# A change to a kernel

A Trainium2 kernel in raw Bass. Each change is traced through the code before it is run; then its result is given, and at the end why.

## The inputs

From the reference program:

~~~python
kernel_name = 'mk_cond_seq_d2_seqx_r4_29cc88'
~~~

The reference program's inputs, by name, type and shape:

~~~text
x: float32 [2, 1024, 288]
cond_1152: float32 [2, 288]
L0_cond_P: float32 [288, 64]
L0_cond_W: float32 [2016, 288]
L0_cond_b: float32 [2016]
L1_cond_qkv_w: float32 [288, 864]
L1_cond_qkv_b: float32 [864]
L1_cond_proj_w: float32 [288, 288]
L1_cond_proj_b: float32 [288]
L1_cond_fc1_w: float32 [288, 1152]
L1_cond_fc1_b: float32 [1152]
L1_cond_fc2_w: float32 [1152, 288]
L1_cond_fc2_b: float32 [288]
L1_cond_ada_w: float32 [288, 1728]
L1_cond_ada_b: float32 [1728]
~~~

## The kernel

This version passes the check below. Parts that the changes do not touch are left out, as marked.

~~~python
from contextlib import ExitStack
import concourse.bass as bass
from concourse import mybir
F32 = mybir.dt.float32
F16 = mybir.dt.float16
ALU = mybir.AluOpType
ACT = mybir.ActivationFunctionType
AX = mybir.AxisListType
B, T, D = 2, 1024, 288
R = 64
H, DH = 16, 18
MLP = 4 * D
P = 128
NT = B * T // P
CH = 512
NCH = B * T // CH
TPC = CH // P
# ... lines 18 to 23 left out
FINE = 64.0
EPS = 1e-6
def build(nc, x, c, pmat, wskew, bskew, qkv_w, qkv_b, proj_w, proj_b, fc1_w, fc1_b, fc2_w, fc2_b, ada_w, ada_b, out):
    with ExitStack() as ctx:
        def sb(name, shape, dt=F32):
            return ctx.enter_context(nc.sbuf_tensor(name, shape, dt))
        def sem(name):
            return ctx.enter_context(nc.semaphore(name))
        psum = ctx.enter_context(nc.psum_tensor("psum", [P, 8, 512], F32))
        bank = [psum[:, i, :] for i in range(8)]
        X = sb("X", [P, NT, D])
        big = sb("big", [P, 22528])
        WL = big[0:WROWS, 0:WTILES * D].rearrange("p (t n) -> p t n", t=WTILES)
        o = WTILES * D
        ZT = big[:, 0:T]
        ROT = big[:, T:T + D]
        AD = big[:, T + D:T + 3 * D].rearrange("p (g n) -> p g n", g=2)
        ADA = big[:, o:o + 18 * D].rearrange("p (b n) -> p b n", b=3)
        o += 18 * D
        SWP = big[:, o:o + 3 * D].rearrange("p (b n) -> p b n", b=3)
        o += 3 * D
        SW1 = big[:, o:o + 12 * D].rearrange("p (b n) -> p b n", b=3)
        o += 12 * D
        SCB = big[0:WROWS, o:o + 2 * D].rearrange("p (b n) -> p b n", b=B)
        o += 6 * D
        SB2 = big[0:1, o:o + D]
        assert o + D <= 22528 - 3 * B * T
        XT = big[:, 22528 - 3 * B * T:22528].rearrange("p (b t) -> p b t", b=3)
        stage = sb("stage", [P, 18 * D])
# ... lines 53 to 55 left out
        WQ = sb("WQ", [P, 5, 3 * D], F16)
        WP = sb("WP", [P, 5, D], F16)
        W1 = sb("W1", [P, 5, MLP], F16)
        W2 = sb("W2", [P, 2, NF, D], F16)
        B2 = sb("B2", [1, 2, D], F16)
        GATE = sb("GATE", [P, 2, B, D])
        MOD = sb("MOD", [P, 4, 3, B])
        ident = sb("ident", [P, P])
        ones = sb("ones", [P, P])
        scratch = sb("scratch", [P, 9320])
        used = [0]
        def part(rows, *dims):
# ... lines 68 to 70 left out
            a = scratch[0:rows, used[0]:used[0] + n]
# ... lines 72 to 77 left out
        VR = part(WROWS, 2, B, WTILES)
# ... lines 79 to 81 left out
        lowrow = sb("lowrow", [P, 1])
# ... lines 83 to 86 left out
        CT = part(P, 3, B)
        SC = part(P, 3, 3, B)
# ... lines 89 to 100 left out
        UP = part(R, B, R)
# ... lines 102 to 107 left out
        assert used[0] <= o
        GATEB = scratch[0:1, o:o + 2 * D].rearrange("p (g n) -> p g n", g=2)
        SC32 = scratch[:, o + 2 * D:o + 2 * D + 96].rearrange("p (b n) -> p b n", b=3)
        ST = sb("ST", [P, 2, 8, NT])
        MV = sb("MV", [P, 2, NT, 2])
        BN = sb("BN", [P, 2, 6])
        FOUR = sb("FOUR", [1, P], F16)
# ... lines 115 to 127 stand in the diff
        o += 5 * CH
        QS = scratch[:, o:o + 4 * CH].bitcast(F16).rearrange("p (a s n) -> p a s n", a=4, s=2)
        assert o + 4 * CH <= 4 * 2112
# ... lines 131 to 137 stand in the diff
        GT = [big[:, 0:NF * CH].bitcast(F16).rearrange("p (s f n) -> p s f n", s=2, f=NF),
              big[:, NF * CH:2 * NF * CH].bitcast(F16).rearrange("p (s f n) -> p s f n", s=2, f=NF)]
        G32 = big[:, 2 * NF * CH:2 * NF * CH + 2 * CH].rearrange("p (a n) -> p a n", a=2)
        YT = big[:, 2 * (NF + 1) * CH:2 * (NF + 1) * CH + 6 * D].rearrange("p (a n) -> p a n", a=6)
        vd = nc.dram_tensor("skew_entries", [B, NSKEW], F32, kind="Internal").ap()
        qkd = nc.dram_tensor("qkv_halves", [2, NCH, 3 * D, CH], F16, kind="Internal").ap()
        in_p, in_c, in_w, in_br, in_ada, in_adab = (sem(n) for n in ("in_p", "in_c", "in_w", "in_br", "in_ada", "in_adab"))
# ... lines 145 to 173 left out
        att_rows = [sem(f"att_rows{i}") for i in range(2)]
        qk_in = [sem(f"qk_in{i}") for i in range(NCH)]
        v_in = [sem(f"v_in{i}") for i in range(NCH)]
        max_in = [sem(f"max_in{i}") for i in range(NCH)]
        mx_ready, mx_used, mx_half = sem("mx_ready"), sem("mx_used"), sem("mx_half")
        s_ready, exp_done = sem("s_ready"), sem("exp_done")
        vg_psum, vg_ready, pv_ready, o_sum, o_norm = (sem(n) for n in ("vg_psum", "vg_ready", "pv_ready", "o_sum", "o_norm"))
# ... lines 181 to 185 left out
        vg_clear, ot_ready, o_turned = sem("vg_clear"), sem("ot_ready"), sem("o_turned")
        PIV = [bank[0], bank[1]]
        AROW = [bank[2], bank[5]]
        FILL = [bank[3], bank[4]]
        EXPM = bank[6]
        MISC = bank[7]
# ... lines 192 to 200 left out
        for n, w in enumerate(work[:FG]):
            pieces += [(n, p_) for p_ in range({"P'": 2, "mod": 1}.get(w, 4 if w[0] == "a" else 6 if w[1] == 3 else 4))]
# ... lines 203 to 208 left out
        EXP_AT = 43
        NEXP = 3 + SQUARINGS
        LAG = 2
        assert FIRST + len(pieces) // PER < R + LAG and EXP_AT + NEXP + 2 < R + LAG
        TURN1_AT = 4
        TURN_AT = 2
        def modulated(n):
# ... lines 216 to 238 stand in the diff
        block = ctx.enter_context(nc.Block())
        @block.sync
        def _(sp):
            for b, (r0, n) in enumerate(BLK):
                sp.dma_start(PS[0:n, b, :], pmat[r0:r0 + n, :]).then_inc(in_p, 16)
            sp.wait_ge(ct_clear, 1)
            for b, (r0, n) in enumerate(BLK):
                sp.dma_start(CT[0:n, b, :], c[:, r0:r0 + n].rearrange("b p -> p b"), allow_slow_non_contiguous=True).then_inc(in_c, 16)
            sp.dma_start(WL, wskew.rearrange("(p t) n -> p t n", p=WROWS)).then_inc(in_w, 16)
            for i in (0, 2, 1, 3):
                b, a = divmod(TPC * i, 8)
                sp.dma_start(X[:, TPC * i:TPC * i + TPC, :], x[b].rearrange("(p a) d -> p a d", a=8)[:, a:a + TPC, :]).then_inc(in_x[i], 16)
            sp.dma_start(BR, bskew.rearrange("(p t) -> p t", p=WROWS)).then_inc(in_br, 16)
            def staged(w, bias, dst, s_):
                sp.dma_start(dst[:, 0:2, :], w[0:2 * P, :].rearrange("(b p) n -> p b n", p=P)).then_inc(s_, 16)
                for g in range(3):
                    sp.dma_start(dst[32 * g:32 * g + 32, 2, :], w[2 * P:D, :]).then_inc(s_, 16)
                for g in range(2):
                    sp.dma_start(dst[96 + g:97 + g, 2, :], bias.rearrange("(a n) -> a n", a=1)).then_inc(s_, 16)
            staged(qkv_w, qkv_b, SWQ, in_wq)
            sp.dma_start(ADAB[:, :], ada_b.rearrange("(a n) -> a n", a=1)).then_inc(in_adab, 16)
            sp.dma_start(GATEB[:, :, :], ada_b.rearrange("(a g v n) -> a g v n", a=1, g=2, v=3)[:, :, 2, :]).then_inc(in_adab, 16)
            for b, (r0, n) in enumerate(BLK):
                sp.dma_start(ADA[0:n, b, :], ada_w[r0:r0 + n, :]).then_inc(in_ada, 16)
            sp.wait_ge(v_all, 1)
            sp.dma_start(vd.rearrange("b (p t) -> p b t", p=WROWS), VR[:, 1]).then_inc(v_out_done, 16)
            sp.wait_ge(v_out_done, 16)
            sp.wait_ge(up_clear, 1)
            for i in range(0, R - 1, 2):
                at, rows = i * (2 * R - 1 - i) // 2, min(2, R - 1 - i)
                src = bass.AP(tensor=vd.tensor, offset=vd.offset + at, ap=[[R - 2 - i, rows], [NSKEW, B], [1, R - 1 - i]])
                sp.dma_start(UP[i:i + rows, :, i + 1:R], src, allow_slow_non_contiguous=True).then_inc(up_in, 16)
            sp.dma_start(SW2, fc2_w.rearrange("(b p) n -> p b n", p=P)).then_inc(in_w2, 16)
            sp.dma_start(SB2[:, :], fc2_b.rearrange("(a n) -> a n", a=1)).then_inc(in_w2, 16)
            staged(proj_w, proj_b, SWP, in_wp)
            staged(fc1_w, fc1_b, SW1, in_w1)
            def halves_out(n):
                for m, (f0, k) in enumerate(MT):
                    idx = NQ * n + m
                    sp.wait_ge(qk_low, idx + 1)
                    sp.dma_start(qkd[:, n, f0:f0 + k, :].rearrange("c f n -> f c n"), QS[0:k, idx % 4, :, :]).then_inc(qk_out[idx % 4], 16)
                for j in range(4):
                    sp.wait_ge(qk_out[j], 16 * len(range(j, NQ * (n + 1), 4)))
            def rows_in(dst, r, n, half, w, s_):
                sp.dma_start(dst[r:r + DH, :].rearrange("p (h c) -> p h c", h=H),
                             qkd[half, n, D * w:D * w + D, :].rearrange("(h d) c -> d h c", h=H)).then_inc(s_, 16)
            def qk_rows(n):
                for w, halves in ((0, (0, 1, 0)), (1, (0, 0, 1))):
                    for c_, half in enumerate(halves):
                        rows_in(QKT[n // 2][:, w, :], R * (n % 2) + DH * c_, n, half, w, qk_in[n])
            def v_rows(n):
                for half in range(2):
                    rows_in(VT, R * (n % 2) + DH * half, n, half, 2, v_in[n])
            def const_rows(n):
                r = R * (n % 2) + HALVES
                for w, k, src in ((0, 8, MASKQ), (1, 9, MASKK)):
                    sp.dma_start(QKT[n // 2][r:r + k, w, :].rearrange("p (h c) -> p h c", h=H),
                                 src.unsqueeze(1).broadcast_to([k, H, CH])).then_inc(att_rows[n // 2], 16)
            def max_row(n):
                sp.wait_ge(mx_half, n + 1)
                r = R * (n % 2) + MROWS
                sp.dma_start(QKT[n // 2][r:r + 1, 0, :].rearrange("p (j u) -> p j u", j=P), MR[:, n, :]).then_inc(max_in[n], 16)
            sp.wait_ge(att_const, 1)
            sp.wait_ge(fill_done, FG)
# ... lines 303 to 305 left out
            qk_rows(0)
            halves_out(1)
            qk_rows(1)
            sp.wait_ge(weights, 8)
            v_rows(0)
            const_rows(2)
            const_rows(3)
# ... lines 313 to 327 stand in the diff
                sp.dma_start(out[t // 8].rearrange("(p a) d -> p a d", a=8)[:, t % 8, :], YT[:, t % 6, :]).then_inc(y_out[t % 6], 16)
            for j in range(6):
                sp.wait_ge(y_out[j], 16 * len(range(j, NT, 6)))
        @block.gpsimd
        def _(pool):
            steps = [0]
            def chain(ins):
# ... lines 335 to 338 left out
            chain(pool.memset(ident[:, :], 0.0))
            chain(pool.memset(below[:, :], -1.0))
            chain(pool.affine_select(out=ident[:, :], in_=ident[:, :], compare_op=ALU.not_equal, fill=1.0, base=0,
# ... lines 342 to 346 left out
            pool.tensor_copy(G[:, R:2 * R], ident[0:R, 0:R]).then_inc(consts, 1)
            pool.wait_ge(consts, 1)
            chain(pool.tensor_scalar(TWO[:, :], ident[:, :], 2.0, None, ALU.mult))
            chain(pool.tensor_scalar(NEGI[:, :], ident[0:R, 0:R], -1.0, None, ALU.mult))
            pool.memset(UP[:, :, :], 0.0).then_inc(up_clear, 1)
            for g in range(2):
                for h in range(2):
                    chain(pool.tensor_copy(II[R * g:R * g + R, R * h:R * h + R], ident[R * g:R * g + R, R * g:R * g + R]))
# ... lines 355 to 360 left out
            chain(pool.tensor_copy(SELV[:, :], ident[:, 0:DH]))
            for j in (DH, R, R + DH):
                chain(pool.tensor_tensor(SELV[:, :], SELV[:, :], ident[:, j:j + DH], ALU.add))
            chain(pool.memset(FOUR[:, :], FINE))
            for src, dst, n, s_ in ((SWQ, WQ, 3 * D, in_wq), (SWP, WP, D, in_wp), (SW1, W1, MLP, in_w1)):
                pool.wait_ge(s_, 96)
                chain(pool.tensor_scalar(src[:, 0:2, :], src[:, 0:2, :], FINE, None, ALU.mult))
# ... lines 368 to 370 left out
                chain(pool.tensor_scalar(src[r, 2, :], src[r, 2, :], FINE, None, ALU.mult))
                chain(pool.tensor_copy(dst[r, 4, :], src[r, 2, :]))
                chain(pool.tensor_scalar(dst[r, 4, :], dst[r, 4, :], lowrow[r, :], None, ALU.mult))
                pool.tensor_tensor(dst[r, 4, :], src[r, 2, :], dst[r, 4, :], ALU.add).then_inc(weights, 1)
            pool.wait_ge(in_w2, 32)
            chain(pool.tensor_scalar(SW2, SW2, FINE, None, ALU.mult))
            chain(pool.tensor_copy(W2[:, 0], SW2))
            pool.tensor_tensor(W2[:, 1], SW2, W2[:, 0], ALU.subtract).then_inc(weights, 1)
            chain(pool.tensor_scalar(SB2[:, :], SB2[:, :], FINE, None, ALU.mult))
            chain(pool.tensor_copy(B2[:, 0], SB2[:, :]))
            pool.tensor_tensor(B2[:, 1], SB2[:, :], B2[:, 0], ALU.subtract).then_inc(weights, 1)
            chain(pool.memset(MASKK, MROW))
# ... lines 383 to 387 left out
            for t in range(NT):
                pool.wait_ge(proj_mul, t + 1)
                pool.tensor_tensor(X[:, t, :], X[:, t, :], YT[:, t % 6, :], ALU.add).then_inc(x_mid, 1)
        @block.tensor
        def _(pe):
# ... lines 393 to 397 left out
            def filler(n, p_):
# ... lines 399 to 401 left out
                if work[n] == "P'":
                    for b, (r0, k) in enumerate(BLK):
                        mm = pe.matmul(f[R * p_:R * p_ + R, r0:r0 + k], PS[0:k, b, :], ident[0:k, 0:k], start=True, stop=True)
                elif work[n] == "mod":
                    pe.wait_ge(fill_done, work.index("ada 0") + 1)
                    for b, (r0, k) in enumerate(BLK):
                        mm = pe.transpose(f[0:k, P * b:P * b + P], AD[:, 0, r0:r0 + k], ident[:, :])
# ... lines 409 to 421 left out
                elif work[n][1] < 3:
# ... lines 423 to 426 left out
                    mm = pe.transpose(f[0:k, P * p_:P * p_ + P], X[:, TPC * i + p_, r0:r0 + k], ident[:, :])
# ... lines 428 to 439 left out
            def gate(n):
                f = MISC
                pe.wait_ge(fill_done, n)
                g, b = divmod(n - FG - 1, 2)
                row = 32 * g + b
                pe.matmul(f[:, 0:D], ident[0:R, row:row + 1].broadcast_to([R, P]), AD[0:R, 1, :], start=True, stop=True).then_inc(fill_ready, 1)
            def skew_matrix():
                pe.wait_ge(consts, 2)
                pe.wait_ge(up_in, 16 * (R // 2))
                for b in range(B):
                    o_ = EXPM[R * b:R * b + R, 0:R]
                    pe.matmul(o_, ident[0:R, 0:R], UP[:, b, :], start=True, stop=False)
                    mm = pe.matmul(o_, UP[:, b, :], NEGI[:, :], start=False, stop=True)
                mm.then_inc(skew_psum, 1)
            def exp_step(n):
# ... lines 455 to 458 left out
                for h in range(2):
                    cols = slice(R * h, R * h + R)
                    for b in range(B):
# ... lines 462 to 465 left out
            for k in range(R + LAG):
                if k < R:
# ... lines 468 to 470 left out
                    pe.matmul(PIV[k % 2][0:R, k:R + k + 1], ident[0:R, k:k + 1].broadcast_to([R, R]), G[:, k:R + k + 1],
# ... lines 472 to 478 left out
                if 0 <= j < R - 1:
                    one = ident[0:R, j:j + 1].broadcast_to([R, R])
# ... lines 481 to 483 left out
                    pe.matmul(AROW[j % 2][0:R, j:R], NEGI[:, j:j + 1].broadcast_to([R, R]), A[:, j:R], start=False, stop=False)
                    pe.wait_ge(a_sign, j + 1)
                    pe.matmul(AROW[j % 2][0:R, j:R], SG[:, j:j + 1].broadcast_to([R, R]), A[:, j:R],
# ... lines 487 to 489 left out
                if k == ROWS_AT:
                    pe.wait_ge(silu, 1)
                    for b in range(B):
                        for kb, (r0, n) in enumerate(BLK):
                            mm = pe.matmul(SPREAD[b][:, r0:r0 + n], SC32[0:n, kb, b:b + 1].broadcast_to([n, P]), ident[0:n, 0:n],
# ... lines 495 to 501 left out
            for b in range(B):
# ... lines 503 to 506 left out
            for b in range(B):
# ... lines 508 to 511 left out
            for b in range(B):
# ... lines 513 to 517 left out
            def delta(t):
                if t >= 2:
                    pe.wait_ge(x_rot, t - 1)
                b, a = divmod(t, 8)
                g = slice(R * b, R * b + R)
                pe.matmul(FILL[t % 2][:, 0:D], ZT[g, P * a:P * a + P], ROT[g, :], start=True, stop=True).then_inc(delta_ready, 1)
            def turn(n):
                attended = NCH <= n < 2 * NCH
                if attended:
                    pe.wait_ge(o_norm, 8 * ((n - NCH) // 2 + 1))
                else:
                    pe.wait_ge(xn_ready, modulated(n) + 1)
                for b, (r0, k) in enumerate(BLK):
# ... lines 531 to 534 left out
                    for j in range(TPC):
                        cols = slice(P * j, P * j + P)
                        rows = 96 if b == 2 else P
                        if not attended:
                            mm = pe.transpose(f[0:rows, cols], XN[:, n % 2, j, r0:r0 + rows], ident[:, :])
                            continue
                        at = D * (TPC * (n - NCH) + j) + r0
                        if b < 2:
                            mm = pe.transpose(f[:, cols], stage[:, at:at + P], ident[:, :])
                        else:
                            for g in range(3):
# ... lines 546 to 562 stand in the diff
                if n == 0:
                    pe.wait_ge(weights, 2)
                    pe.wait_ge(ht_ones, 2)
                for m, (f0, k) in enumerate(MT):
                    if m == TURN_AT and n + 1 < NCH:
                        turn(n + 1)
                    idx = NQ * n + m
                    if idx >= 3:
                        pe.wait_ge(qk_low, idx - 2)
# ... lines 572 to 579 stand in the diff
                        gate(FG + 1 + m - (NQ - 4))
            for t in range(TPC + 2):
                delta(t)
            for p_ in range(4):
                filler(FG, p_)
            turn(0)
            for t in range(TPC + 2, 2 * TPC):
                delta(t)
# ... lines 588 to 646 stand in the diff
                    pe.wait_ge(weights, 4)
                for j in range(TPC):
                    t = TPC * (n - NCH) + j
                    if t >= 3:
                        pe.wait_ge(proj_mul, t - 2)
                    for p_, (a_, w_, r) in enumerate(PARTS):
                        mm = pe.matmul(QB[t % 3][:, 0:D], HT[0:r, n % 2, a_, P * j:P * j + P], WP[0:r, w_, :], start=(p_ == 0), stop=(p_ == 6))
# ... lines 654 to 673 left out
            def fc2(n):
                c_ = n - 2 * NCH
                pe.wait_ge(g_low, NF * (c_ + 1))
                if c_ == 0:
                    pe.wait_ge(weights, 8)
                g = GT[c_ % 2]
                for j in range(TPC):
                    t = TPC * c_ + j
# ... lines 682 to 696 left out
        def _(act):
            act.wait_ge(in_c, 48)
            act.activation(SC[:, 0], CT[:, :, :], ACT.Exp, scale=-1.0).then_inc(silu_e, 1)
            def fill_out(n):
                act.wait_ge(fill_ready, n + 1)
                f = FILL[n % 2] if n < FG else MISC
                if n > FG:
                    g, b = divmod(n - FG - 1, 2)
                    cp = act.mul(GATE[:, g, b, :], f[:, 0:D], 1.0 / (FINE * FINE))
                elif work[n] == "P'":
                    cp = act.copy(PT2[:, :], f[:, 0:D])
                elif work[n] == "mod":
                    act.wait_ge(consts, 2)
                    fv = f[:, 0:3 * P].rearrange("p (m v b) -> p v m b", m=3, v=4)[:, :, :, 0:B]
                    for q in range(2):
                        cp = act.activation(MOD[:, q:4:2, 0:2, :], fv[:, q:4:2, 0:2, :], ACT.Copy, scale=FINE, bias=FINE * q)
                        for rep in range(3):
                            cp = act.activation(MOD[32 * rep:32 * rep + 32, q:4:2, 2, :], fv[0:32, q:4:2, 2, :], ACT.Copy, scale=FINE, bias=FINE * q)
                            if rep < 2 or q == 0:
                                cp.then_inc(mod_part, 1)
                elif work[n][0] == "a":
                    g = int(work[n][-1])
                    rows = 32 * len(ADA_ROWS[g])
                    cp = act.copy(AD[0:rows, g, :], f[0:rows, 0:D])
                else:
                    i, b = work[n]
                    if b < 3:
                        k = BLK[b][1]
                        cp = act.copy(XT[0:k, b, CH * i:CH * i + CH], f[0:k, :])
                    else:
                        act.wait_ge(v_all, 1)
                        cp = act.copy(ZT[:, CH * i:CH * i + CH], f[:, :])
                cp.then_inc(fill_done, 1)
            for k in range(R + LAG + 1):
                if k < R - 1:
                    act.wait_ge(piv_inv, k + 1)
                    act.activation(RHO[:, k:k + 1], RI[:, k:k + 1], ACT.Sqrt, scale=1.0).then_inc(rho_ready, 1)
# ... lines 734 to 737 left out
                    act.activation(ROWS[:, k % 4, k:R], PIV[k % 2][0:R, k:R], ACT.Copy, scale=RHO[:, k:k + 1]).then_inc(row_ready, 1)
# ... lines 739 to 741 left out
                if k == ROWS_AT:
                    for b in range(B):
                        act.wait_ge(row_psum, b + 1)
                        act.copy(SCB[:, b, :], SPREAD[b][0:WROWS, 0:D]).then_inc(rows_sb, 1)
                if k == EXP_AT:
                    act.wait_ge(skew_psum, 1)
                    for h in range(2):
                        act.mul(XX[:, R * h:R * h + R], EXPM[:, 0:R], (1 - 2 * h) * 2.0 ** -SQUARINGS).then_inc(skew_ready, 1)
            act.wait_ge(diag, 2)
            act.activation(dg[:, 2:3], dg[:, 0:1], ACT.Sqrt, scale=1.0).then_inc(root, 1)
            def norm_root(q):
                l, t0, k = NORMS[q]
                act.wait_ge(stats, q + 1)
                act.activation(ST[:, l, 1, t0:t0 + k], ST[:, l, 0, t0:t0 + k], ACT.Sqrt).then_inc(root2, 1)
            def turn_out(n, l):
# ... lines 757 to 763 stand in the diff
                    act.wait_ge(fc1_ready, NF * (n - 2 * NCH - 1))
                for b in range(3):
                    idx = 3 * n + b
                    act.wait_ge(tr_ready, idx + 1)
                    rows = 96 if b == 2 else P
                    batch = (n % NCH) // 2
                    src, high = TRB[idx % 2][0:rows, :], HT[0:rows, n % 2, 4 if b == 2 else b, :]
# ... lines 771 to 773 left out
                    if l is None:
                        act.mul(high, src, FINE).then_inc(cast_done, 1)
# ... lines 776 to 781 left out
                    for dst, s_ in ((full, t32_ready), (high, cast_done)):
                        act.activation(dst, src, ACT.Identity, scale=MOD[0:rows, 2 * l + 1, b, batch:batch + 1],
                                       bias=MOD[0:rows, 2 * l, b, batch:batch + 1]).then_inc(s_, 1)
            def qkv_out(n):
                for m, (f0, k) in enumerate(MT):
                    if m == TURN_AT and n + 1 < NCH:
                        turn_out(n + 1, 0)
                    idx = NQ * n + m
# ... lines 790 to 792 left out
                    act.mul(QS[0:k, idx % 4, 0, :], QB[idx % 3][0:k, :], QSCALE / (FINE * FINE)).then_inc(qk_high, 1)
                    if n == 0 and m >= NQ - 4:
                        fill_out(FG + 1 + m - (NQ - 4))
            norm_root(0)
            turn_out(0, 0)
            fill_out(FG)
            norm_root(1)
            for n in range(NCH):
                qkv_out(n)
                if n + 2 < NCH:
# ... lines 803 to 831 stand in the diff
                    turn_out(n + 1, None)
            norm_root(NCH)
            turn_out(2 * NCH, 1)
            norm_root(NCH + 1)
            def gelu(n):
                for m in range(NF):
# ... lines 838 to 843 left out
                    act.activation(G32[:, idx % 2, :], FB[idx % 3], ACT.Gelu, scale=1.0 / (FINE * FINE)).then_inc(gelu_sb, 1)
# ... lines 845 to 847 left out
        def _(dve):
# ... lines 849 to 854 left out
            def silu_cond():
# ... lines 856 to 858 left out
                dve.reciprocal(SC[:, 2], SC[:, 1]).then_inc(silu_e, 1)
                dve.wait_ge(silu_e, 3)
                dve.tensor_tensor(SC32[:, :, 0:B], SC[:, 2], CT[:, :, :], ALU.mult).then_inc(silu, 1)
            def skew_entries(t):
# ... lines 863 to 865 left out
                for b in range(B):
                    n = B * t + b
                    if n >= 4:
                        dve.wait_ge(v_sum, n - 3)
                    dve.tensor_tensor_reduce(JUNK[:, n % 4, :], WL[:, t, :], SCB[:, b, :], 1.0, 0.0, ALU.mult, ALU.add,
                                             VR[:, 0, b, t:t + 1]).then_inc(v_sum, 1)
            def sign(j):
                dve.scalar_tensor_tensor(out=SG[:, j:j + 1], in0=A[:, j:j + 1], scalar=0.0, in1=TWO[0:R, j:j + 1],
                                         op0=ALU.is_ge, op1=ALU.mult).then_inc(a_sign, 1)
            def exp_out(n):
                dst = YY[:, (n + 1) % 2, :]
                if n == -1:
                    dve.wait_ge(skew_ready, 2)
                    op = dve.scalar_tensor_tensor(out=dst, in0=XX[:, :], scalar=0.25, in1=II[:, :], op0=ALU.mult, op1=ALU.add)
                else:
                    dve.wait_ge(exp_psum, n + 1)
                    if n < 2:
                        op = dve.scalar_tensor_tensor(out=dst, in0=EXPM[:, 0:2 * R], scalar=1.0 / (3 - n), in1=II[:, :], op0=ALU.mult, op1=ALU.add)
                    elif n == 2:
                        op = dve.tensor_copy(dst, EXPM[:, 0:2 * R])
                    else:
                        dve.wait_ge(exp_sb, n + 1)
                        op = dve.scalar_tensor_tensor(out=dst, in0=YY[:, n % 2, :], scalar=2.0, in1=EXPM[:, 0:2 * R], op0=ALU.mult, op1=ALU.add)
# ... lines 889 to 891 left out
            for k in range(R + LAG):
                j = k - LAG
                if k < R:
                    dve.wait_ge(piv_row, k + 1)
                    dve.reciprocal(RI[:, k:k + 1], PIV[k % 2][0:R, k:k + 1]).then_inc(piv_inv, 1)
                if k < R - 1:
                    dve.wait_ge(piv_inv, k + 1)
                    dve.tensor_scalar(CG[:, k:k + 1], G[:, k:k + 1], RI[:, k:k + 1], below[:, k:k + 1], ALU.mult, ALU.mult).then_inc(gcoef, 1)
                    dve.wait_ge(gcoef, k + 1)
                    dve.scalar_tensor_tensor(out=G[:, k + 1:R + k + 1], in0=PIV[k % 2][0:R, k + 1:R + k + 1], scalar=CG[:, k:k + 1],
                                             in1=G[:, k + 1:R + k + 1], op0=ALU.mult, op1=ALU.add).then_inc(g_new, 1)
                if 0 <= j < R - 1:
                    dve.wait_ge(a_row, j + 1)
                    dve.reciprocal(RA[:, j:j + 1], AROW[j % 2][0:R, j:j + 1]).then_inc(a_piv, 1)
                    dve.wait_ge(a_piv, j + 1)
                    dve.tensor_scalar(CA[:, j:j + 1], A[:, j:j + 1], RA[:, j:j + 1], below[:, j:j + 1], ALU.mult, ALU.mult).then_inc(acoef, 1)
                    dve.wait_ge(acoef, j + 1)
                    dve.scalar_tensor_tensor(out=A[:, j + 1:R], in0=AROW[j % 2][0:R, j + 1:R], scalar=CA[:, j:j + 1],
                                             in1=A[:, j + 1:R], op0=ALU.mult, op1=ALU.add).then_inc(a_new, 1)
# ... lines 911 to 916 left out
                if k == V_AT + WTILES:
                    dve.wait_ge(v_sum, B * WTILES)
                    dve.wait_ge(in_br, 16)
                    dve.tensor_tensor(VR[:, 1], VR[:, 0], BR.unsqueeze(1).broadcast_to([WROWS, B, WTILES]), ALU.add).then_inc(v_all, 1)
# ... lines 921 to 924 left out
            for n, src in ((0, RI), (1, SG)):
                dve.tensor_tensor_reduce(DJ[:, n, :], src[:, :], ident[0:R, 0:R], 1.0, 0.0, ALU.mult, ALU.add, dg[:, n:n + 1]).then_inc(diag, 1)
            dve.wait_ge(root, 1)
            dve.wait_ge(diag, 2)
            dve.reciprocal(dg[:, 3:4], dg[:, 2:3]).then_inc(root, 1)
            dve.wait_ge(root, 2)
            dve.tensor_scalar(dg[:, 4:5], dg[:, 3:4], dg[:, 0:1], dg[:, 2:3], ALU.mult, ALU.add).then_inc(root, 1)
            dve.tensor_scalar(dg[:, 5:6], dg[:, 1:2], 0.5, 0.5, ALU.mult, ALU.subtract).then_inc(root, 1)
            dve.wait_ge(root, 4)
            dve.wait_ge(g_new, R)
            for g in range(2):
                dve.tensor_scalar(V2[R * g:R * g + R, :], G[:, R:2 * R], dg[:, 4:5], dg[:, 5:6], ALU.mult, ALU.mult).then_inc(basis, 1)
# ... lines 937 to 942 left out
            def stat(l, t):
# ... lines 944 to 946 left out
                dve.bn_stats(BN[:, t % 2, :], X[:, t, :]).then_inc(bn_s, 1)
                dve.wait_ge(bn_s, 2 * idx + 1)
                dve.bn_aggr(MV[:, l, t, :], BN[:, t % 2, :]).then_inc(bn_s, 1)
            def norm_scales(q):
# ... lines 951 to 956 left out
                dve.reciprocal(s_[:, 2, :], s_[:, 1, :]).then_inc(scales, 1)
                dve.wait_ge(scales, 5 * q + 1)
                dve.tensor_tensor(s_[:, 3, :], s_[:, 2, :], s_[:, 2, :], ALU.mult).then_inc(scales, 1)
                dve.wait_ge(scales, 5 * q + 2)
                dve.tensor_tensor(s_[:, 4, :], s_[:, 3, :], s_[:, 0, :], ALU.mult).then_inc(scales, 1)
                dve.wait_ge(scales, 5 * q + 3)
                dve.tensor_scalar(s_[:, 5, :], s_[:, 4, :], -0.5, 1.5, ALU.mult, ALU.add).then_inc(scales, 1)
                dve.wait_ge(scales, 5 * q + 4)
                dve.tensor_tensor(s_[:, 6, :], s_[:, 5, :], s_[:, 2, :], ALU.mult).then_inc(scales, 1)
                dve.wait_ge(scales, 5 * q + 5)
            def source(n, l):
                if n >= 2:
                    dve.wait_ge(tr_ready, 3 * n - 3)
                for j in range(TPC):
                    t = TPC * (n % NCH) + j
                    dve.tensor_scalar(XN[:, n % 2, j, 0:D], X[:, t, :], MV[:, l, t, 0:1], ST[:, l, 6, t:t + 1],
                                      ALU.subtract, ALU.mult).then_inc(xn_main, 1)
                dve.wait_ge(xn_main, TPC * (modulated(n) + 1))
                dve.tensor_copy(XN[:, n % 2, :, D:DX].rearrange("p t (a c) -> p t a c", a=2),
                                XN[:, n % 2, :, D - 32:D].unsqueeze(2).broadcast_to([P, TPC, 2, 32])).then_inc(xn_ready, 1)
            def split(n):
                for b in range(3):
# ... lines 979 to 981 left out
                    low = HT[rows, n % 2, 4 if b == 2 else 2 + b, :]
                    high = HT[rows, n % 2, 4 if b == 2 else b, :]
                    if NCH <= n < 2 * NCH:
                        dve.scalar_tensor_tensor(out=low, in0=TRB[idx % 2][rows, :], scalar=FINE, in1=high,
                                                 op0=ALU.mult, op1=ALU.subtract).then_inc(split_done, 1)
                    else:
# ... lines 988 to 1000 stand in the diff
                dve.wait_ge(ht_ones, 2 * n + 2)
            def rotated(t):
                dve.wait_ge(delta_ready, t + 1)
                dve.tensor_tensor(X[:, t, :], FILL[t % 2][:, 0:D], X[:, t, :], ALU.add).then_inc(x_rot, 1)
                if t >= 1:
                    dve.wait_ge(x_rot, t)
# ... lines 1007 to 1022 left out
            norm_scales(1)
            source(1, 0)
            for n in range(NCH):
                for m, (f0, k) in enumerate(MT):
                    if m == TURN_AT and n + 1 < NCH:
                        split(n + 1)
                    idx = NQ * n + m
# ... lines 1030 to 1067 stand in the diff
                    split(n + 1)
                for j in range(TPC):
                    t = TPC * (n - NCH) + j
                    dve.wait_ge(proj_ready, t + 1)
                    if t >= 6:
                        dve.wait_ge(x_mid, t - 5)
                    dve.tensor_tensor(YT[:, t % 6, :], QB[t % 3][:, 0:D], GATE[:, 0, t // 8, :], ALU.mult).then_inc(proj_mul, 1)
# ... lines 1075 to 1087 left out
            def gelu_split(n):
                c_ = n - 2 * NCH
                for m in range(NF):
                    if m == TURN1_AT and n + 1 < 3 * NCH:
                        split(n + 1)
                    idx = NF * c_ + m
                    dve.wait_ge(gelu_sb, idx + 1)
                    if m == 0 and c_ >= 2:
                        dve.wait_ge(fc2_ready, TPC * (c_ - 1))
                    dve.tensor_scalar(GT[c_ % 2][:, 0, m, :], G32[:, idx % 2, :], FINE, None, ALU.mult).then_inc(g_high, 1)
                    dve.wait_ge(g_high, idx + 1)
                    dve.scalar_tensor_tensor(out=GT[c_ % 2][:, 1, m, :], in0=G32[:, idx % 2, :], scalar=FINE,
                                             in1=GT[c_ % 2][:, 0, m, :], op0=ALU.mult, op1=ALU.subtract).then_inc(g_low, 1)
            def result(n):
                for j in range(TPC):
# ... lines 1103 to 1106 left out
                    dve.tensor_tensor(YT[:, t % 6, :], YB[t % 2][:, 0:D], GATE[:, 1, t // 8, :], ALU.mult).then_inc(y_mul, 1)
                    dve.wait_ge(y_mul, t + 1)
                    dve.tensor_tensor(YT[:, t % 6, :], YT[:, t % 6, :], X[:, t, :], ALU.add).then_inc(y_ready, 1)
# ... lines 1110 to 1133 left out
~~~

## The check

Each version is built for the chip and then run in the instruction-level simulator with its race detector on. The run must end, and the outputs must be finite and agree with the reference within bounds. A version can fail by a data race, a semaphore race, a deadlock, NaN or inf, wrong values, a read of memory that it has not written, or a refusal by the build. The simulator fills memory that was never written with NaN and refuses most reads of bytes that still belong to an earlier tile.

## Change 1, to the kernel above

~~~diff
--- before.py
+++ after.py
@@ -115,13 +115,13 @@
         SELV = sb("SELV", [P, DH], F16)
         MX = sb("MX", [P, NCH, 64])
         MR = sb("MR", [P, NCH, 64], F16)
-        RD = sb("RD", [P, 2, 16])
+        RD = sb("RD", [P, 2, 2, 16])
         o = 0
         DX = D + 64
         XN = scratch[:, o:o + 2 * TPC * DX].rearrange("p (a t n) -> p a t n", a=2, t=TPC)
         o += 2 * TPC * DX
         T32 = scratch[:, o:o + 2 * CH].rearrange("p (a n) -> p a n", a=2)
-        VG = scratch[:, o:o + 2 * CH].rearrange("p (a g d) -> p a g d", a=2, g=16)
+        VG = scratch[:, 0:4 * CH].rearrange("p (a c g d) -> p a c g d", a=2, c=2, g=16)
         o += 2 * CH
         OT = [scratch[:, o + a_ * 5 * CH // 2:o + a_ * 5 * CH // 2 + CH] for a_ in range(2)]
         HT = scratch[:, o:o + 5 * CH].bitcast(F16).rearrange("p (a s n) -> p a s n", a=2, s=5)
@@ -131,7 +131,7 @@
         QKT = [big[:, 14336:22528].bitcast(F16).rearrange("p (w c) -> p w c", w=2),
                big[:, 0:8192].bitcast(F16).rearrange("p (w c) -> p w c", w=2)]
         VT = big[:, 8192:12288].bitcast(F16)
-        E = big[:, 12288:12288 + 3 * CH].rearrange("p (a n) -> p a n", a=3)
+        E = big[:, 12288:12288 + 4 * CH].rearrange("p (a c n) -> p a c n", a=2, c=2)
         CST = big[:, 12288 + 3 * CH:14336].bitcast(F16)
         MASKQ, MASKK = CST[0:8, 0:CH], CST[0:9, CH:2 * CH]
         AO = stage[:, 0:NT * D].rearrange("p (b a e c d) -> p b a e c d", b=B, a=8, e=2, c=8)
@@ -216,23 +216,27 @@
             return n if n < NCH else n - NCH
         TRB = [bank[0], bank[1]]
         QB = [bank[2], bank[5], bank[6]]
-        MXB, SB, VB, PO, OB = [bank[3], bank[4]], [bank[0], bank[1]], bank[2], [bank[5], bank[6]], bank[7]
+        MXB, SB, VB, PO = [bank[3], bank[4]], [bank[0], bank[1]], [bank[2], bank[7]], [bank[5], bank[6]]
+        OB = VB
         FB = [bank[2], bank[3], bank[4]]
         YB = [bank[5], bank[6]]
         PARTS = ((0, 0, P), (1, 1, P), (2, 0, P), (3, 1, P), (0, 2, P), (1, 3, P), (4, 4, 98))
         MT = [(126 * m, min(126, 3 * D - 126 * m)) for m in range(7)]
         NQ = len(MT)
-        UNITS = 16 * NCH
+        UNITS = 16 * B
         QSCALE = 8.0
         MROW = 16.0
         MASK = (240.0, -60000.0)
         HALVES = 3 * DH
         MROWS = HALVES + 8
-        LEAD = 32
-        AHEAD = (2, 2, 2, 2, 2, 3, 3)
-        assert sum(AHEAD) == 16 and len(AHEAD) == NQ and LEAD == 2 * 16
+        AHEAD = {2: (0, 0, 0, 1, 1, 1, 1), 3: (2, 2, 2, 2, 2, 2, 0)}
+        LATER = {st: 1 if st < 12 else 2 for st in range(2, 15)}
+        assert sum(AHEAD[2]) + sum(AHEAD[3]) == 16 and sum(LATER.values()) == 16
+        def before(n, m):
+            return (sum(AHEAD[2]) if n == 3 else 0) + sum(AHEAD[n][:m])
+        def later(st):
+            return [16 + sum(LATER[i] for i in range(2, st)) + k for k in range(LATER.get(st, 0))]
         NORMS = [(0, TPC * n, TPC) for n in range(NCH)] + [(1, 8 * b, 8) for b in range(B)]
-        BEHIND = 2
         def operand(n, w, u, g, rows):
             r = R * (n % 2)
             return QKT[n // 2][r:r + rows, w, 4 * u + g:4 * u + g + 64 * P - 63:64]
@@ -313,15 +317,14 @@
             v_rows(1)
             halves_out(2)
             qk_rows(2)
-            max_row(0)
             halves_out(3)
             qk_rows(3)
+            max_row(0)
             max_row(1)
             sp.wait_ge(vg_psum, 4)
             v_rows(2)
+            v_rows(3)
             max_row(2)
-            sp.wait_ge(vg_psum, 8)
-            v_rows(3)
             max_row(3)
             for t in range(NT):
                 sp.wait_ge(y_ready, t + 1)
@@ -546,17 +549,20 @@
                                 mm = pe.matmul(f[32 * g:32 * g + 32, cols], stage[:, at:at + 32], ident[:, :], start=True, stop=True)
                     mm.then_inc(tr_ready, 1)
             def maxima(s_):
-                n, u = divmod(s_, 16)
+                b, u = divmod(s_, 16)
                 if u == 0:
-                    pe.wait_ge(qk_in[n], 96)
-                    pe.wait_ge(att_rows[n // 2], 64)
+                    for n in (2 * b, 2 * b + 1):
+                        pe.wait_ge(qk_in[n], 96)
+                    pe.wait_ge(att_rows[b], 64)
                 if s_ == 0:
                     pe.wait_ge(x_rot, NT)
-                if s_ >= 2:
-                    pe.wait_ge(mx_used, s_ - 1)
+                else:
+                    pe.wait_ge(mx_used, s_)
                 for g in range(4):
-                    mm = pe.matmul(MXB[s_ % 2][:, P * g:P * g + P], operand(n, 0, u, g, MROWS), operand(n, 1, u, g, MROWS),
-                                   start=True, stop=True)
+                    for c_ in range(2):
+                        n = 2 * b + c_
+                        mm = pe.matmul(MXB[c_][:, P * g:P * g + P], operand(n, 0, u, g, MROWS), operand(n, 1, u, g, MROWS),
+                                       start=True, stop=True)
                 mm.then_inc(mx_ready, 1)
             def qkv(n):
                 pe.wait_ge(split_done, 3 * n + 3)
@@ -572,8 +578,8 @@
                     for p_, (a_, w_, r) in enumerate(PARTS):
                         mm = pe.matmul(QB[idx % 3][0:k, :], WQ[0:r, w_, f0:f0 + k], HT[0:r, n % 2, a_, :], start=(p_ == 0), stop=(p_ == 6))
                     mm.then_inc(qk_ready, 1)
-                    for s_ in range(AHEAD[m] if n >= 2 else 0):
-                        maxima(16 * (n - 2) + sum(AHEAD[:m]) + s_)
+                    for s_ in range(AHEAD[n][m] if n >= 2 else 0):
+                        maxima(before(n, m) + s_)
                     if m < TPC and n + 2 < NCH:
                         delta(TPC * (n + 2) + m)
                     if n == 0 and m >= NQ - 4:
@@ -588,59 +594,65 @@
             for n in range(NCH):
                 qkv(n)
             def scores(s_):
-                n, u = divmod(s_, 16)
+                b, u = divmod(s_, 16)
                 if u == 0:
-                    pe.wait_ge(max_in[n], 16)
-                if s_ >= 2:
-                    pe.wait_ge(exp_done, s_ - 1)
+                    for n in (2 * b, 2 * b + 1):
+                        pe.wait_ge(max_in[n], 16)
+                if s_ >= 1:
+                    pe.wait_ge(exp_done, s_)
                 for g in range(4):
-                    mm = pe.matmul(SB[s_ % 2][:, P * g:P * g + P], operand(n, 1, u, g, MROWS + 1), operand(n, 0, u, g, MROWS + 1),
-                                   start=True, stop=True)
+                    for c_ in range(2):
+                        n = 2 * b + c_
+                        mm = pe.matmul(SB[c_][:, P * g:P * g + P], operand(n, 1, u, g, MROWS + 1), operand(n, 0, u, g, MROWS + 1),
+                                       start=True, stop=True)
                 mm.then_inc(s_ready, 1)
             def v_groups(w):
-                n, q = divmod(w, 4)
-                r = R * (n % 2)
+                b, q = divmod(w, 4)
                 if q == 0:
-                    pe.wait_ge(v_in[n], 32)
-                if w:
-                    pe.wait_ge(vg_ready, w)
+                    for n in (2 * b, 2 * b + 1):
+                        pe.wait_ge(v_in[n], 32)
+                if w >= 2:
+                    pe.wait_ge(o_norm, 2 * (w - 1))
                 for g in range(16):
-                    mm = pe.matmul(VB[:, DH * g:DH * g + DH], VT[r:r + 2 * DH, 16 * q + g:16 * q + g + 64 * P - 63:64], SELV[r:r + 2 * DH, :],
-                                   start=True, stop=True)
+                    for c_ in range(2):
+                        r = R * c_
+                        at = 16 * q + g
+                        mm = pe.matmul(VB[c_][:, DH * g:DH * g + DH], VT[r:r + 2 * DH, at:at + 64 * P - 63:64], SELV[r:r + 2 * DH, :],
+                                       start=True, stop=True)
                 mm.then_inc(vg_psum, 1)
             def values(s_):
                 w, q = divmod(s_, 4)
                 pe.wait_ge(exp_done, s_ + 1)
                 if q == 0:
                     pe.wait_ge(vg_ready, w + 1)
-                    if w >= 2:
-                        pe.wait_ge(ot_ready, w - 1)
-                for g in range(4):
-                    mm = pe.matmul(PO[w % 2][32 * g:32 * g + 32, P * q:P * q + P], VG[:, w % 2, 4 * q + g, :],
-                                   E[:, s_ % 3, P * g:P * g + P], start=True, stop=True)
+                    if w:
+                        pe.wait_ge(ot_ready, w)
+                for c_ in range(2):
+                    for g in range(4):
+                        mm = pe.matmul(PO[c_][32 * g:32 * g + 32, P * q:P * q + P], VG[:, w % 2, c_, 4 * q + g, :],
+                                       E[:, s_ % 2, c_, P * g:P * g + P], start=True, stop=True)
                 mm.then_inc(pv_ready, 1)
             def turn_values(w):
                 pe.wait_ge(ot_ready, w + 1)
-                if w:
-                    pe.wait_ge(o_norm, w)
-                for q in range(4):
-                    mm = pe.transpose(OB[:, P * q:P * q + P], OT[w % 2][:, P * q:P * q + P], ident[:, :])
-                mm.then_inc(o_turned, 1)
+                pe.wait_ge(vg_ready, min(w + 2, UNITS // 4))
+                for c_ in range(2):
+                    for q in range(4):
+                        mm = pe.transpose(OB[c_][:, P * q:P * q + P], OT[c_][:, P * q:P * q + P], ident[:, :])
+                    mm.then_inc(o_turned, 1)
             pe.wait_ge(cast_done, 3 * NCH)
             pe.wait_ge(qk_low, NQ * NCH)
             v_groups(0)
-            for s_ in range(LEAD, UNITS + LEAD + 4):
-                st = s_ - LEAD
-                if s_ < UNITS:
-                    maxima(s_)
-                if 0 <= st < UNITS:
+            for st in range(UNITS + 3):
+                if st < UNITS:
+                    for s_ in later(st):
+                        maxima(s_)
                     scores(st)
-                if 0 <= st - BEHIND < UNITS:
-                    values(st - BEHIND)
-                    if st % 4 == 2 and st // 4 + 1 < UNITS // 4:
-                        v_groups(st // 4 + 1)
-                if st >= 7 and st % 4 == 3:
+                if 1 <= st <= UNITS:
+                    values(st - 1)
+                if st >= 4 and st % 4 == 2:
                     turn_values(st // 4 - 1)
+                if st % 4 == 3 and st // 4 + 1 < UNITS // 4:
+                    v_groups(st // 4 + 1)
             def project(n):
                 pe.wait_ge(split_done, 3 * n + 3)
                 if n == NCH:
@@ -757,7 +769,7 @@
                 if 2 <= n < NCH:
                     act.wait_ge(qk_ready, NQ * (n - 1))
                 elif n < NCH + 2 and l is None:
-                    act.wait_ge(o_turned, UNITS // 4)
+                    act.wait_ge(o_turned, 2 * (UNITS // 4))
                 elif NCH < n < 2 * NCH + 2:
                     act.wait_ge(proj_ready, TPC * (n - NCH - 1))
                 elif n >= 2 * NCH + 2:
@@ -803,29 +815,35 @@
                     norm_root(n + 2)
             def exponentials(s_):
                 act.wait_ge(s_ready, s_ + 1)
-                if s_ >= 3:
-                    act.wait_ge(pv_ready, s_ - 2)
-                act.activation(E[:, s_ % 3, :], SB[s_ % 2], ACT.Exp, scale=DH ** -0.5 / (QSCALE * QSCALE)).then_inc(exp_done, 1)
+                if s_ == 1:
+                    act.wait_ge(att_rows[1], 64)
+                if s_ >= 2:
+                    act.wait_ge(pv_ready, s_ - 1)
+                act.activation(E[:, s_ % 2, :, :], psum[:, 0:2, :], ACT.Exp, scale=DH ** -0.5 / (QSCALE * QSCALE)).then_inc(exp_done, 1)
             def v_out(w):
                 act.wait_ge(vg_psum, w + 1)
                 if w == 0:
                     act.wait_ge(vg_clear, 2)
                 if w >= 2:
                     act.wait_ge(pv_ready, 4 * w - 4)
-                act.mul(VG[:, w % 2, :, 0:DH], VB[:, 0:16 * DH].rearrange("p (g d) -> p g d", g=16), 1.0 / QSCALE).then_inc(vg_ready, 1)
+                for c_ in range(2):
+                    cp = act.mul(VG[:, w % 2, c_, :, 0:DH], VB[c_][:, 0:16 * DH].rearrange("p (g d) -> p g d", g=16), 1.0 / QSCALE)
+                cp.then_inc(vg_ready, 1)
             def values_out(w):
                 act.wait_ge(pv_ready, 4 * w + 4)
-                if w >= 2:
-                    act.wait_ge(o_turned, w - 1)
-                act.copy(OT[w % 2], PO[w % 2]).then_inc(ot_ready, 1)
+                if w >= 1:
+                    act.wait_ge(o_turned, 2 * w)
+                for c_ in range(2):
+                    cp = act.copy(OT[c_], PO[c_])
+                cp.then_inc(ot_ready, 1)
             v_out(0)
-            for st in range(UNITS + 4):
+            for st in range(UNITS + 1):
                 if st < UNITS:
                     exponentials(st)
-                if st >= BEHIND and st % 4 == 2 and st // 4 + 1 < UNITS // 4:
+                if st >= 4 and st % 4 == 0:
+                    values_out(st // 4 - 1)
+                if st % 4 == 3 and st // 4 + 1 < UNITS // 4:
                     v_out(st // 4 + 1)
-                if st >= 6 and st % 4 == 2:
-                    values_out((st - 6) // 4)
             turn_out(NCH, None)
             for n in range(NCH, 2 * NCH):
                 if n + 1 < 2 * NCH:
@@ -988,13 +1006,14 @@
                         dve.wait_ge(t32_ready, 3 * modulated(n) + b + 1)
                         dve.tensor_tensor(low, T32[rows, idx % 2, :], high, ALU.subtract).then_inc(split_done, 1)
             def maximum(s_):
-                n, u = divmod(s_, 16)
+                b, u = divmod(s_, 16)
                 dve.wait_ge(mx_ready, s_ + 1)
-                dve.tensor_reduce(MX[:, n, 4 * u:4 * u + 4], MXB[s_ % 2].rearrange("p (g c) -> p g c", g=4), AX.X, ALU.max,
-                                  negate=True).then_inc(mx_used, 1)
+                dve.tensor_reduce(MX[:, 2 * b:2 * b + 2, 4 * u:4 * u + 4], psum[:, 3:5, :].rearrange("p a (g c) -> p a g c", g=4),
+                                  AX.X, ALU.max, negate=True).then_inc(mx_used, 1)
                 if u == 15:
                     dve.wait_ge(mx_used, s_ + 1)
-                    dve.tensor_scalar(MR[:, n, :], MX[:, n, :], 1.0 / MROW, None, ALU.mult).then_inc(mx_half, 1)
+                    for n in (2 * b, 2 * b + 1):
+                        dve.tensor_scalar(MR[:, n, :], MX[:, n, :], 1.0 / MROW, None, ALU.mult).then_inc(mx_half, 1)
             def ones_rows(n):
                 for a_ in range(2):
                     dve.memset(HT[96:P, a_, 4, :], FINE).then_inc(ht_ones, 1)
@@ -1030,38 +1049,39 @@
                     dve.wait_ge(qk_high, idx + 1)
                     dve.scalar_tensor_tensor(out=QS[0:k, idx % 4, 1, :], in0=QB[idx % 3][0:k, :], scalar=QSCALE / (FINE * FINE),
                                              in1=QS[0:k, idx % 4, 0, :], op0=ALU.mult, op1=ALU.subtract).then_inc(qk_low, 1)
-                    for s_ in range(AHEAD[m] if n >= 2 else 0):
-                        maximum(16 * (n - 2) + sum(AHEAD[:m]) + s_)
+                    for s_ in range(AHEAD[n][m] if n >= 2 else 0):
+                        maximum(before(n, m) + s_)
                     if m < TPC and n + 2 < NCH:
                         rotated(TPC * (n + 2) + m)
                 if n + 2 < NCH:
                     norm_scales(n + 2)
                     source(n + 2, 0)
             dve.wait_ge(split_done, 3 * NCH)
-            dve.memset(VG[:, :, :, :], 0.0).then_inc(vg_clear, 1)
+            dve.memset(scratch[:, 0:4 * CH], 0.0).then_inc(vg_clear, 1)
             dve.wait_ge(vg_clear, 1)
-            dve.memset(VG[:, :, :, DH:DH + 1], 1.0).then_inc(vg_clear, 1)
+            dve.memset(VG.rearrange("p a c g d -> p (a c g) d")[:, :, DH:DH + 1], 1.0).then_inc(vg_clear, 1)
             def normalise(w):
-                n, q = divmod(w, 4)
-                dve.wait_ge(o_turned, w + 1)
+                b, q = divmod(w, 4)
                 if w == 0:
                     dve.wait_ge(weights, 8)
-                if w >= 2:
-                    dve.wait_ge(o_norm, w - 1)
-                po = OB.rearrange("p (g d) -> p g d", g=16)
-                dve.reciprocal(RD[:, w % 2, :], po[:, :, DH]).then_inc(o_sum, 1)
-                dve.wait_ge(o_sum, w + 1)
-                dve.tensor_tensor(AO[:, n // 2, :, :, 4 * (n % 2) + q, :],
-                                  po[:, :, 0:DH].rearrange("p (a e) d -> p a e d", e=2),
-                                  RD[:, w % 2, :].rearrange("p (a e) -> p a e", e=2).unsqueeze(3).broadcast_to([P, 8, 2, DH]),
-                                  ALU.mult).then_inc(o_norm, 1)
-            for s_ in range(LEAD, UNITS + LEAD + 5):
-                if s_ < UNITS:
+                for c_ in range(2):
+                    i = 2 * w + c_
+                    dve.wait_ge(o_turned, i + 1)
+                    if w:
+                        dve.wait_ge(o_norm, i - 1)
+                    po = OB[c_].rearrange("p (g d) -> p g d", g=16)
+                    dve.reciprocal(RD[:, w % 2, c_, :], po[:, :, DH]).then_inc(o_sum, 1)
+                    dve.wait_ge(o_sum, i + 1)
+                    dve.tensor_tensor(AO[:, b, :, :, 4 * c_ + q, :],
+                                      po[:, :, 0:DH].rearrange("p (a e) d -> p a e d", e=2),
+                                      RD[:, w % 2, c_, :].rearrange("p (a e) -> p a e", e=2).unsqueeze(3).broadcast_to([P, 8, 2, DH]),
+                                      ALU.mult).then_inc(o_norm, 1)
+            for st in range(UNITS + 3):
+                for s_ in later(st):
                     maximum(s_)
-                st = s_ - LEAD
-                if st >= 8 and st % 4 == 0:
-                    normalise(st // 4 - 2)
-            dve.wait_ge(o_norm, UNITS // 4)
+                if st >= 4 and st % 4 == 2:
+                    normalise(st // 4 - 1)
+            dve.wait_ge(o_norm, UNITS // 2)
             split(NCH)
             for n in range(NCH, 2 * NCH):
                 if n + 1 < 2 * NCH:
~~~

### Trace

1. The hunks in order.
- RD becomes [P,2,2,16]. VG moves to `scratch[:, 0:4*CH]`, shaped (a c g d).
- E becomes `big[12288:14336]`, two slots by two chunks.
- VB = OB = banks 2 and 7. UNITS = 16*B = 32. LEAD and BEHIND go; AHEAD becomes a dict keyed by n, and LATER, `before` and `later` come in.
- Sync: `max_row(0)` moves after `qk_rows(3)`, and `v_rows(3)` moves up beside `v_rows(2)`.
- PE: maxima, scores, v_groups, values and turn_values handle two chunks each, with a new loop. Semaphores: mx_used, exp_done, vg_ready, o_norm, ot_ready, o_turned.
- ACT: exponentials, v_out and values_out over two chunks; `turn_out` waits for o_turned 16.
- DVE: maximum over banks 3 and 4, a VG memset, normalise twice per group, and the final o_norm wait of 16.

2. VG storage. VG is now scratch columns 0 to 2047, inside XN (2*4*352 = 2816 columns). The DVE memset follows `dve.wait_ge(split_done, 3 * NCH)`. The split of n=3 waits for t32_ready, which ACT raises after tr_ready, so PE's transposes out of XN are over. The later `source(8, 1)` waits for tr_ready 21, from PE work issued after all values. VG no longer meets T32 at 2816. Closed.

3. E and the masks. CST starts at 12288+1536 = 13824, which is `E[:, 1, 1, :]`. Could exp(1) overwrite the masks while DMAs read them? `if s_ == 1: act.wait_ge(att_rows[1], 64)` covers const_rows(2) and const_rows(3), 2*2*16 = 64. att_rows[0] was awaited by PE in maxima(0), before any s_ready. Closed.

4. Maxima during qkv. AHEAD[2] sums to 4 and AHEAD[3] to 12; `before(3,0)` = 4, so units 0..15 run once. LATER gives one unit for st 2..11 and two for 12..14, 10+6 = 16, units 16..31. PE and DVE use the same counts. maxima(s) waits for mx_used s, so DVE has left banks 3 and 4. At n=2, m=3, PE needs qk_in[0], qk_in[1] and att_rows[0]. `qk_rows(1)` is issued after `halves_out(1)`, which needs only qk_low 14, already reachable. The rest of the SP preamble is left out, but maxima(0) in the passing code already needs att_rows[0] at 64. The 96-count wait on qk_in[1] is six row DMAs of 16. No cycle.

5. Row tiles. Partitions 0 and 64 now alternate in maxima, scores and v_groups. The Trainium skill's PSUM page warns that different row tiles must not write one bank at the same time. MXB[c_], SB[c_] and VB[c_] give each row tile its own bank. Closed.

6. Operand forms. The exp reads `psum[:, 0:2, :]`, 1024 fp32 per partition, into [P,2,512]. The max reads [P,2,4,128] and writes [P,2,4]. Engine, memory and shapes agree; PSUM is a single input each time.

7. Sync order. `max_row(0)` needs mx_half 1, given after maximum(15) at n=3, m=5; `halves_out(3)` needs only qk_low 28. vg_psum 4 means groups 0..3, all of b=0, issued by st=11 with max_in[0] and max_in[1] only. Then v_rows(2) and v_rows(3) overwrite VT safely. max_row(2) needs mx_half 3, given at st=14, before scores(16). v_groups(4) at st=15 finds v_in[2] and v_in[3] on their way. No deadlock.

8. Score pipeline. scores(s) waits for exp_done s, so banks 0 and 1 are free. exp(s) waits for pv_ready s-1, so values(s-2) has left E slot s%2. values(4) at st=5 waits for vg_ready 2 and ot_ready 1. ACT raises those at st=3 (v_out(1), fed by v_groups(1) at PE st=3) and st=4 (values_out(0), fed by values(3) at PE st=4). values_out(w) waits for o_turned 2w, so OT is free. It progresses.

9. Banks 2 and 7, shared by v_groups and turn_values. Writers on PE: v_groups(w) at st=4w-1 and turn_values(w) at st=4w+6. Readers: ACT v_out(w) and DVE normalise(w).
- First trips: v_groups(0) follows cast_done 12, and ACT's MISC reads at n=0 precede that on ACT's strict FIFO. v_groups(1) at st=3 follows values(0), which waited for vg_ready 1. turn_values(0) at st=6 waits for vg_ready 2. v_groups(2) at st=7 waits for `o_norm, 2 * (w - 1)` = 2, normalise(0) complete.
- Middle: turn_values(3) at st=18 waits for vg_ready 5. v_groups(4) at st=15 had waited for o_norm 6, so normalise(2) is complete before turn_values(3) overwrites the banks.

10. Last trips. The old turn_values held `if w: pe.wait_ge(o_norm, w)`; that wait is gone, and v_groups carries it instead. Is there a v_groups between turn_values(6) and turn_values(7)? `st // 4 + 1 < UNITS // 4` allows st=27 → v_groups(7), waiting for o_norm 12, which covers normalise(5). At st=31 the index is 8 and nothing is issued. turn_values(6) runs at st=30 and turn_values(7) at st=34.

11. Other order between normalise(6) on DVE and turn_values(7) on PE. From st=30 to 34 PE runs scores(30), scores(31), values(29..31) and turn_values(7).
- scores and values wait for exp_done. values(28) waited for vg_ready 8 and ot_ready 7.
- `pe.wait_ge(vg_ready, min(w + 2, UNITS // 4))` is 8, already reached by v_out(7) at ACT st=27.
- `pe.wait_ge(ot_ready, w + 1)` is 8, from values_out(7), which waits for pv_ready 32 and o_turned 14. o_turned 14 says PE finished writing turn 6; it says nothing of DVE's reading.
- exponentials waits for s_ready and pv_ready only. Maxima, the other DVE link, end at st=14.
No path leads from o_norm 13 or 14 to turn_values(7). Its transposes overwrite banks 2 and 7 while the reciprocal and tensor_tensor of normalise(6), reading `OB[c_]`, are unordered with them. The PSUM page calls a TensorE write beside a VectorE read of one bank and quadrant a collision.

12. Downstream. AO index `4 * c_ + q` matches the old layout; turn(n) waits for o_norm 8 or 16, eight per batch. project writes bank 2 after split_done, which follows DVE's wait for o_norm 16. Those close.

13. Forecast. One fault remains: the last group's turn lost its wait on normalise(6). It is a missing happens-before edge on every schedule, though actual overlap is unlikely because several units lie between. The race detector should report it as a data race in PSUM banks 2 and 7.

Verdict before the run: it fails with a data race (chance of passing: 10 in 100).

### Result

The version failed with a data race.

~~~text
PsumBankConflict: PSUM bank conflict (core 0): PE WRITE(psum) and the earlier DVE READ(psum) both use PSUM bank 2, partitions 0-31, and nothing orders them: the earlier instruction is DVE instruction #743 and engine PE is only synchronized with DVE instructions through #741.
Prior Instruction I-6278 : DVE TensorTensor wait:S[o_sum]>=13 out=[dt.float32@stage_set+2340:[[5184, 128], [144, 16], [1, 18]]] in=[dt.float32@psum_set+1024:[[4096, 128], [32, 16], [1, 18]], dt.float32@RD_set:[[64, 128], [1, 16], [0, 18]]] op=AluOpType.mult  update:S[o_norm]++1
Current Instruction I-2814 :  PE Matmult wait:S[vg_ready]>=8 out=[dt.float32@psum_set+1024:[[4096, 128], [1, 128]]] in=[dt.float32@ident_set:[[128, 128], [1, 128]], dt.float32@scratch_set+3840:[[9320, 128], [1, 128]]] start_tensor_calc=True stop_tensor_calc=True is_transpose=True tile_size=(128, 128) tile_position=(0, 0) 
~~~

## Trying a fix

Step 11 found this fault. DVE #743, waiting for `o_sum` 13, is the c_=0 tensor_tensor of normalise(6). The PE transpose reads `OT[0]` at scratch 3840 in turn_values(7). Through #741 covers only `o_norm` 12. A repair can supply `o_norm` 14 before that turn.

~~~diff
--- before.py
+++ after.py
@@ -636,4 +636,6 @@
                 pe.wait_ge(ot_ready, w + 1)
                 pe.wait_ge(vg_ready, min(w + 2, UNITS // 4))
+                if w:
+                    pe.wait_ge(o_norm, 2 * w)
                 for c_ in range(2):
                     for q in range(4):
~~~

Turn w now waits for both chunks of normalise(w-1); for turn 7 that is count 14, which covers both banks. DVE reaches normalise(w-1) at st=4w+2, PE reaches turn w at st=4w+6, and the turn and maxima that DVE needs are already issued, so no cycle forms. For earlier turns the wait repeats what v_groups(w+1) ensured. A second fault hidden behind this late one, in left-out lines or in the numbers, remains a small risk. Chance of passing: 91 in 100.

The patched version passed the check.

The patched version passes, so the added `pe.wait_ge(o_norm, 2 * w)` closes the missing edge and no second fault appears; it was not run on a chip. It cures the fault: at w=7 it supplies the 14 that was missing. For w=1 to 6 `v_groups(w + 1)` has already waited for that count, so nothing of the two-chunk form is given up.

## Why change 1 failed

A PE write must be ordered after an earlier DVE read of the data that it overwrites. Even where the bytes differ, the two may not meet in one PSUM bank and 32-partition quadrant; the Trainium skill's PSUM page says that the chip does not arbitrate between them. Here both cover all 128 partitions of the bank. Before the change, `if w: pe.wait_ge(o_norm, w)` in `turn_values` gave that order for `OB`. A chip lacks the edge too: an overlap raises an error and can return wrong data, though the units in between make one unlikely (not run).

The trace in hindsight. Steps 10 and 11 hold and decided the case: they found the last trip, where no `v_groups` follows to carry the wait. Recounted and in agreement: LATER's 16 units, qk_low 14 and 28, att_rows 64, o_turned 14 and 16, VG ending at 2048 below T32 at 2816.

The patched version differs only by the wait and passes, which settles in the simulator the doubts on E over the masks, VG over XN and the Sync order. Step 13's "actual overlap is unlikely" is an estimate that no run shows. Step 4 leaned on the left-out Sync lines by way of the passing kernel's wait.

To carry over. When a wait on a buffer's reader is moved to another writer of the same buffer, run both writers' trips to the end: where the other writer stops earlier, the last rewrite is unordered with the reader unless some other chain of waits orders them.
